# PSUM bank layout for the group-mean columns and the other small statistics results in a two-pass GroupNorm, quantised 1x1 convolution and residual kernel

A Trainium2 kernel in raw Bass, reviewed for correctness before it was run.

## The reference

~~~python
import numpy as np
import jax
import jax.numpy as jnp
def _softmax(x, axis=-1):
    return jax.nn.softmax(x, axis=axis)
def _gelu(x):
    return jax.nn.gelu(x, approximate=True)
def _silu(x):
    return jax.nn.silu(x)
def _sigmoid(x):
    return jax.nn.sigmoid(x)
def _layernorm(x, axis=-1, eps=1e-5):
    m = jnp.mean(x, axis=axis, keepdims=True)
    v = jnp.var(x, axis=axis, keepdims=True)
    return (x - m) / jnp.sqrt(v + eps)
def _scatter_add(tgt, idx, src, axis=0):
    return tgt.at[idx].add(src)
def _segment_sum(src, seg, n):
    return jax.ops.segment_sum(src, seg, n)
kernel_name = 'mk_conv_preact_d1_conv_nchw64_bc1bca'
def setup_inputs(seed: int = 0):
    np.random.seed(seed)
    _w = jnp.asarray
    def _rec_inputs():
        import jax
        import jax.numpy as jnp
        _gk = jax.random.key(seed)
        x = -7.109e-05 + 0.9999 * jax.random.normal(jax.random.fold_in(_gk, 1), (16, 64, 256, 256), jnp.float32)
        return x
    x = _rec_inputs()
    def _L0_conv_setup():
        import jax, jax.numpy as jnp
        import numpy as np
        EPS = 1e-08
        QMAX = 127.0
        def _act_quant(x):
            xc = jnp.clip(x, -8.0, 8.0)
            s = jnp.maximum(jnp.max(jnp.abs(jax.lax.stop_gradient(xc))), EPS) / QMAX
            x_int = jnp.clip(jnp.round(xc / s), -QMAX, QMAX)
            return xc + jax.lax.stop_gradient(x_int * s - xc)
        def _weight_quant(w):
            s = jnp.maximum(jnp.mean(jnp.abs(w), axis=(1, 2, 3), keepdims=True), EPS)
            w_q = jnp.clip(jnp.round(w / s), -1.0, 1.0)
            return w + jax.lax.stop_gradient(w_q * s - w)
        key = jax.random.key(seed)
        k1, k2 = jax.random.split(key)
        x = jax.random.normal(k1, (16, 64, 256, 256), dtype=jnp.float32)
        w = jax.random.normal(k2, (64, 64, 1, 1), dtype=jnp.float32) * np.sqrt(2.0 / 64.0)
        return {'x': x, 'weight': w}
    _L0_conv_all = _L0_conv_setup()
    _L0_conv_in = {k: v for k, v in _L0_conv_all.items() if k in ('weight', )}
    del _L0_conv_all
    return {
        "x": x,
        "L0_conv_weight": _L0_conv_in["weight"],
    }
def reference(x, L0_conv_weight):
    import jax
    import jax.numpy as jnp
    def _L0_conv_ref(x, weight):
        import jax, jax.numpy as jnp
        import numpy as np
        EPS = 1e-08
        QMAX = 127.0
        def _act_quant(x):
            xc = jnp.clip(x, -8.0, 8.0)
            s = jnp.maximum(jnp.max(jnp.abs(jax.lax.stop_gradient(xc))), EPS) / QMAX
            x_int = jnp.clip(jnp.round(xc / s), -QMAX, QMAX)
            return xc + jax.lax.stop_gradient(x_int * s - xc)
        def _weight_quant(w):
            s = jnp.maximum(jnp.mean(jnp.abs(w), axis=(1, 2, 3), keepdims=True), EPS)
            w_q = jnp.clip(jnp.round(w / s), -1.0, 1.0)
            return w + jax.lax.stop_gradient(w_q * s - w)
        xq = _act_quant(x)
        wq = _weight_quant(weight)
        return jax.lax.conv_general_dilated(xq, wq, window_strides=(1, 1), padding=((0, 0), (0, 0)), lhs_dilation=(1, 1), rhs_dilation=(1, 1), dimension_numbers=('NCHW', 'OIHW', 'NCHW'), feature_group_count=1)
    def _gn(v, G=32, eps=1e-5):
        B_, C_, H_, W_ = v.shape
        g = v.reshape(B_, G, C_ // G, H_, W_)
        m = jnp.mean(g, axis=(2, 3, 4), keepdims=True)
        s = jnp.var(g, axis=(2, 3, 4), keepdims=True)
        return ((g - m) / jnp.sqrt(s + eps)).reshape(v.shape)
    def _ln_c(v, eps=1e-6):
        m = jnp.mean(v, axis=1, keepdims=True)
        s = jnp.var(v, axis=1, keepdims=True)
        return (v - m) / jnp.sqrt(s + eps)
    def _ln_t(v, eps=1e-5):
        m = jnp.mean(v, axis=-1, keepdims=True)
        s = jnp.var(v, axis=-1, keepdims=True)
        return (v - m) / jnp.sqrt(s + eps)
    def _to_tokens(v):
        B_, C_, H_, W_ = v.shape
        return v.reshape(B_, C_, H_ * W_).transpose(0, 2, 1)
    def _from_tokens(t, like):
        B_, C_, H_, W_ = like.shape
        return t.transpose(0, 2, 1).reshape(B_, C_, H_, W_)
    x = x + _L0_conv_ref(_gn(x), L0_conv_weight)
    return x
_drawn_inputs = setup_inputs
def setup_inputs(seed=0):
    import zlib
    import numpy as np
    out = dict(_drawn_inputs(seed))
    spreads = {}
    factors = {}
    for name, (base, spread) in spreads.items():
        noise = np.random.default_rng([zlib.crc32(name.encode()), seed]).standard_normal(out[name].shape)
        drawn = base * np.exp(spread * noise) if base else spread * noise
        out[name] = jnp.asarray(drawn.astype(out[name].dtype))
    for name, factor in factors.items():
        out[name] = (out[name] * factor).astype(out[name].dtype)
    return out
~~~

## The kernel before

This version failed with a data race:

~~~text
PsumBankConflict: PSUM bank conflict (core 0): DVE READ(product) and the earlier PE WRITE(product) both use PSUM bank 0, partitions 0-31, and nothing orders them: the earlier instruction is PE instruction #4 and engine DVE is only synchronized with PE instructions through #3. Two engines may not access one 2048-byte PSUM bank within the same 32-partition quadrant at the same time, reads included and whether or not their bytes overlap (here partitions 0-127 on PE and 0-127 on DVE): the bank is one single-ported RAM per partition and the hardware does not arbitrate. On trn2 the NEFF runs to completion and NRT reports TRAINIUM_NC_ERROR_TYPE_PSUM_COLLISION (NRT_EXEC_COMPLETED_WITH_ERR, code 1004), a colliding read can return corrupted data and a colliding Activation or DVE write is mostly dropped; measured for every pairing of a PE write, an Activation read or write and a DVE read or write in one block, clean across quadrants and across banks. Order the two with a semaphore wait, or put them on different banks. (neuron-cc's scheduler fences such pairs, in a pass concourse does not run; Tile serializes the accesses to each PSUM bank.)
Prior Instruction I-1656 :  PE Matmult wait:S[act_summed]>=R[PE_tmp_1653] out=[dt.float32@product_set+1:[[4096, 128], [1, 1]]] in=[dt.float32@act_sums_set+1:[[8, 128], [1, 1]], dt.float32@neg_mean_of_set:[[128, 128], [1, 128]]] start_tensor_calc=True stop_tensor_calc=False tile_size=(128, 128) tile_position=(0, 0) 
[cut]
~~~

~~~python
from contextlib import ExitStack
import concourse.bass as bass
from concourse import mybir
ALU = mybir.AluOpType
ACT = mybir.ActivationFunctionType
AX_X = mybir.AxisListType.X
F32 = mybir.dt.float32
BF16 = mybir.dt.bfloat16
P = 128
COLS = 4096
SLOTS = 8
BANK = 512
HALF = COLS // 2
GROUPS_NORM = 32
GN_EPS = 1e-5
QUANT_EPS = 1e-8
QMAX = 127.0
CLIP = 8.0
ROUND = 1.5 * 2**23
RELOAD_LAG = 3
PAIRED = 1088
def preact_quant_conv_kernel(nc: bass.Bass, x: bass.AP, weight: bass.AP, out: bass.AP):
    B, C, H, W = x.shape
    PIX = H * W
    CO = weight.shape[0]
    assert CO == C and 2 * C == P and P % C == 0
    group_size = (C // GROUPS_NORM) * PIX
    GP = group_size // COLS
    GC = P // GP
    CHUNKS = B * C * PIX // (P * COLS)
    TURNS = CHUNKS // SLOTS
    TILES = B * C // P
    TC = PIX // COLS
    CH_G = C // GROUPS_NORM
    KC = P // (CH_G * GC)
    assert GP == 32 and GC == 4 and CHUNKS == TILES * KC == TILES * TC and TC % SLOTS == 0
    x_flat = x.rearrange("b c h w -> (b c h w)")
    x_groups = x_flat.rearrange("(k p f) -> k p f", p=P, f=COLS)
    x_rows = x_flat.rearrange("(t p c f) -> t c p f", t=TILES, p=P, f=COLS)
    out_rows = out.rearrange("b c h w -> (b c h w)").rearrange("(t p c f) -> t c p f", t=TILES, p=P, f=COLS)
    w_rows = weight.rearrange("o i a b -> o (i a b)")
    with ExitStack() as ctx:
        def sb(name, shape, dt=F32):
            return ctx.enter_context(nc.sbuf_tensor(name, shape, dt))
        def sem(name):
            return ctx.enter_context(nc.semaphore(name))
        ring = sb("ring", [P, SLOTS, COLS])
        levels = sb("levels", [P, 2, COLS])
        rounded = sb("rounded", [P, 2, COLS], BF16)
        clipped = sb("clipped", [P, 2, COLS], BF16)
        act_junk = [levels[:, 0, b * HALF:b * HALF + COLS - 2 * PAIRED] for b in range(2)]
        dve_junk = [levels[:, 1, b * HALF:b * HALF + PAIRED] for b in range(2)]
        act_sums = sb("act_sums", [P, SLOTS])
        dve_sums = sb("dve_sums", [P, SLOTS])
        group_stats = sb("group_stats", [P, 2, CHUNKS])
        square_sums = sb("square_sums", [P, CHUNKS])
        square_maxs = sb("square_maxs", [P, CHUNKS])
        var_eps = sb("var_eps", [P, CHUNKS])
        std = sb("std", [P, CHUNKS])
        work = sb("work", [P, 2, CHUNKS])
        largest = sb("largest", [P, 1])
        peak = sb("peak", [1, 2])
        amax = sb("amax", [P, 8])
        act_affine = sb("act_affine", [P, 2, TILES])
        tile_affine = sb("tile_affine", [P, 2, 1])
        out_scale = sb("out_scale", [P, 1])
        w_wide = sb("w_wide", [P, P])
        w_small = sb("w_small", [P, 4])
        w_below = sb("w_below", [P, P])
        w_tern = sb("w_tern", [P, P], BF16)
        w_lhsT = sb("w_lhsT", [P, P], BF16)
        ident = sb("ident", [P, P])
        ident_bf = sb("ident_bf", [P, P], BF16)
        neg_mean_of = sb("neg_mean_of", [P, P])
        ones_row = sb("ones_row", [1, P])
        pick = clipped[:, :, :].rearrange("p b n -> p (b n)").bitcast(F32)[:, 0:KC * (P + GC * CH_G)]
        product = ctx.enter_context(nc.psum_tensor("product", [P, 2, HALF], F32))
        means_ps = product[:, 0, 0:SLOTS]
        w_ps = product[:, 0, BANK:BANK + P]
        var_ps = product[:, 0, 2 * BANK:2 * BANK + CHUNKS]
        row_ps = product[0:1, 0, 3 * BANK:3 * BANK + P]
        peak_ps = product[:, 1, 0:1]
        picked_ps = product[:, 1, BANK:BANK + 2 * TILES].rearrange("p (s t) -> p s t", s=2)
        w_cleared = sem("w_cleared")
        w_loaded = sem("w_loaded")
        zeroed = sem("zeroed")
        consts_ready = sem("consts_ready")
        w_tern_ready = sem("w_tern_ready")
        w_transposed = sem("w_transposed")
        w_lhsT_ready = sem("w_lhsT_ready")
        loaded = [sem(f"loaded{s}") for s in range(SLOTS)]
        act_summed = sem("act_summed")
        dve_summed = sem("dve_summed")
        mean_made = sem("mean_made")
        mean_kept = sem("mean_kept")
        squared = sem("squared")
        maxed = sem("maxed")
        var_made = sem("var_made")
        var_kept = sem("var_kept")
        std_guess = sem("std_guess")
        rstd_kept = sem("rstd_kept")
        picked = sem("picked")
        rows_maxed = sem("rows_maxed")
        row_turned = sem("row_turned")
        peak_kept = sem("peak_kept")
        peak_spread = sem("peak_spread")
        amax_guess = sem("amax_guess")
        quant_ready = sem("quant_ready")
        vec_step = sem("vec_step")
        tile_affine_set = sem("tile_affine_set")
        scaled = sem("scaled")
        round_done = sem("round_done")
        clip_done = sem("clip_done")
        multiplied = sem("multiplied")
        combined = sem("combined")
        stored = [sem(f"stored{s}") for s in range(SLOTS)]
        block = ctx.enter_context(nc.Block())
        @block.sync
        def _(sp):
            for s in range(SLOTS):
                sp.dma_start(ring[:, s, :], x_groups[s]).then_inc(loaded[s], 16)
            with sp.Fori(1, TURNS) as turn:
                for s in range(SLOTS):
                    sp.wait_ge(maxed, turn * SLOTS + (s - SLOTS + 1))
                    sp.dma_start(ring[:, s, :], x_groups[turn * SLOTS + s]).then_inc(loaded[s], 16)
            for s in range(SLOTS):
                sp.wait_ge(maxed, CHUNKS - SLOTS + s + 1)
                sp.dma_start(ring[:, s, :], x_rows[0, s]).then_inc(loaded[s], 16)
            def row_tile(t, first=False, last=False):
                for c in range(TC):
                    s = c % SLOTS
                    sp.wait_ge(combined, t * (2 * TC) + 2 * (c + 1))
                    sp.dma_start(out_rows[t, c], ring[:, s, :]).then_inc(stored[s], 16)
                    n = c - RELOAD_LAG + SLOTS
                    if (first and n < SLOTS) or (last and n >= TC):
                        continue
                    s = n % SLOTS
                    sp.wait_ge(stored[s], t * (16 * TC // SLOTS) + 16 * (n // SLOTS))
                    src = x_rows[t, n] if n < TC else x_rows[t + 1, n - TC]
                    sp.dma_start(ring[:, s, :], src).then_inc(loaded[s], 16)
            row_tile(0, first=True)
            with sp.Fori(1, TILES - 1) as t:
                row_tile(t)
            row_tile(TILES - 1, last=True)
            for s in range(SLOTS):
                sp.wait_ge(stored[s], 16 * CHUNKS // SLOTS)
        @block.gpsimd
        def _(pool):
            pool.memset(w_wide[:, :], 0.0).then_inc(w_cleared, 1)
            pool.memset(ident[:, :], 0.0).then_inc(zeroed, 1)
            pool.memset(ident_bf[:, :], 0.0).then_inc(zeroed, 1)
            pool.memset(pick, 0.0).then_inc(zeroed, 1)
            pool.wait_ge(zeroed, 3)
            for m in (ident, ident_bf):
                pool.affine_select(out=m[:, :], in_=m[:, :], compare_op=ALU.not_equal, fill=1.0, base=0,
                                   pattern=[[-1, P]], channel_multiplier=1).then_inc(consts_ready, 1)
            step = P + CH_G * GC
            spots = pick.rearrange("p (k n) -> p k n", n=step)[:, :, 0:CH_G * GC]
            spots = spots.rearrange("p k (j e) -> p k j e", e=CH_G)
            pool.affine_select(out=spots, in_=spots, compare_op=ALU.not_equal, fill=1.0, base=0,
                               pattern=[[0, KC], [-GP, GC], [0, CH_G]], channel_multiplier=1).then_inc(consts_ready, 1)
        CONSTS = 2 + 1 + 1 + GC
        @block.scalar
        def _(act):
            act.wait_ge(w_cleared, 1)
            for b in range(2):
                rows = slice(b * C, (b + 1) * C)
                act.dma_start(w_wide[rows, rows], w_rows).then_inc(w_loaded, 16)
            def row_sums(s, loads):
                act.wait_ge(loaded[s], loads)
                nc.scalar.activation(act_junk[s % 2], ring[:, s, 2 * PAIRED:COLS], ACT.Copy,
                                     accum_out=act_sums[:, s:s + 1]).then_inc(act_summed, 1)
            def squares(s, k):
                act.wait_ge(mean_kept, k + 1)
                nc.scalar.activation(ring[:, s, :], ring[:, s, :], ACT.Square,
                                     bias=group_stats[:, 0, bass.ds(k, 1)],
                                     accum_out=square_sums[:, bass.ds(k, 1)]).then_inc(squared, 1)
            row_sums(0, 16)
            def turn_of_ring(turn, last=False):
                for s in range(SLOTS):
                    if s + 1 < SLOTS:
                        row_sums(s + 1, turn * 16 + 16)
                    elif not last:
                        row_sums(0, turn * 16 + 32)
                    squares(s, turn * SLOTS + s)
            with act.Fori(0, TURNS - 1) as turn:
                turn_of_ring(turn)
            turn_of_ring(TURNS - 1, last=True)
            act.wait_ge(var_kept, 1)
            nc.scalar.activation(std[:, :], var_eps[:, :], ACT.Sqrt).then_inc(std_guess, 1)
            act.wait_ge(peak_spread, 1)
            nc.scalar.activation(amax[:, 0:1], peak_ps, ACT.Sqrt).then_inc(amax_guess, 1)
            act.wait_ge(quant_ready, 1)
            def row_tile(t, first=False):
                nc.scalar.activation(tile_affine[:, :, :], act_affine[:, :, bass.ds(t, 1)],
                                     ACT.Copy).then_inc(tile_affine_set, 1)
                act.wait_ge(tile_affine_set, t + 1)
                for c in range(TC):
                    s = c % SLOTS
                    act.wait_ge(loaded[s], t * (16 * TC // SLOTS) + 16 * (TURNS + c // SLOTS + 1))
                    if not (first and c < 2):
                        act.wait_ge(round_done, t * TC + (c - 1))
                    nc.scalar.activation(levels[:, c % 2, :], ring[:, s, :], ACT.Identity,
                                         bias=tile_affine[:, 1, :],
                                         scale=tile_affine[:, 0, :]).then_inc(scaled, 1)
            row_tile(0, first=True)
            with act.Fori(1, TILES) as t:
                row_tile(t)
        @block.vector
        def _(dve):
            steps = [0]
            def then(instruction):
                steps[0] += 1
                instruction.then_inc(vec_step, 1)
                dve.wait_ge(vec_step, steps[0])
            nc.vector.memset(ones_row[:, :], 1.0).then_inc(consts_ready, 1)
            then(nc.vector.memset(neg_mean_of[:, :], 0.0))
            for g in range(GC):
                rows = slice(g * GP, (g + 1) * GP)
                nc.vector.memset(neg_mean_of[rows, rows], -1.0 / group_size).then_inc(consts_ready, 1)
            dve.wait_ge(w_loaded, 32)
            then(nc.vector.tensor_reduce(w_small[:, 0:1], w_wide[:, :], AX_X, ALU.add,
                                         apply_absolute_value=True))
            then(nc.vector.tensor_scalar(w_small[:, 1:2], w_small[:, 0:1], 1.0 / C, QUANT_EPS, ALU.mult, ALU.max))
            then(nc.vector.tensor_scalar(w_small[:, 2:3], w_small[:, 1:2], 0.5, None, ALU.mult))
            then(nc.vector.tensor_scalar(w_small[:, 3:4], w_small[:, 1:2], -0.5, None, ALU.mult))
            then(nc.vector.tensor_scalar(w_below[:, :], w_wide[:, :], w_small[:, 3:4], None, ALU.is_lt))
            nc.vector.scalar_tensor_tensor(w_tern[:, :], w_wide[:, :], w_small[:, 2:3], w_below[:, :],
                                           ALU.is_gt, ALU.subtract).then_inc(w_tern_ready, 1)
            dve.wait_ge(w_transposed, 1)
            nc.vector.tensor_copy(w_lhsT[:, :], w_ps).then_inc(w_lhsT_ready, 1)
            def row_sums(s, loads):
                dve.wait_ge(loaded[s], loads)
                nc.vector.scalar_tensor_tensor(dve_junk[s % 2], ring[:, s, 0:PAIRED], 0.0, ring[:, s, PAIRED:2 * PAIRED],
                                               ALU.add, ALU.add,
                                               accum_out=dve_sums[:, s:s + 1]).then_inc(dve_summed, 1)
            def keep_mean(s, k):
                dve.wait_ge(mean_made, k + 1)
                nc.vector.tensor_copy(group_stats[:, 0, bass.ds(k, 1)], means_ps[:, s:s + 1]).then_inc(mean_kept, 1)
            def maxima(s, k):
                dve.wait_ge(squared, k + 1)
                nc.vector.tensor_reduce(square_maxs[:, bass.ds(k, 1)], ring[:, s, :], AX_X, ALU.max).then_inc(maxed, 1)
            row_sums(0, 16)
            row_sums(1, 16)
            keep_mean(0, 0)
            def turn_of_ring(turn, last=False):
                for s in range(SLOTS):
                    k = turn * SLOTS + s
                    if not (last and s + 2 >= SLOTS):
                        row_sums((s + 2) % SLOTS, turn * 16 + 16 * (1 + (s + 2) // SLOTS))
                    if not (last and s + 1 >= SLOTS):
                        keep_mean((s + 1) % SLOTS, k + 1)
                    maxima(s, k)
            with dve.Fori(0, TURNS - 1) as turn:
                turn_of_ring(turn)
            turn_of_ring(TURNS - 1, last=True)
            half_rstd = group_stats[:, 1, :]
            dve.wait_ge(var_made, 1)
            nc.vector.tensor_scalar(var_eps[:, :], var_ps, -1.0, GN_EPS, ALU.mult, ALU.add).then_inc(var_kept, 1)
            dve.wait_ge(std_guess, 1)
            then(nc.vector.reciprocal(work[:, 0, :], std[:, :]))
            then(nc.vector.tensor_tensor(work[:, 1, :], work[:, 0, :], var_eps[:, :], ALU.mult))
            then(nc.vector.tensor_tensor(work[:, 0, :], work[:, 1, :], std[:, :], ALU.add))
            nc.vector.reciprocal(half_rstd, work[:, 0, :]).then_inc(rstd_kept, 1)
            dve.wait_ge(rstd_kept, 1)
            then(nc.vector.tensor_tensor(work[:, 0, :], square_maxs[:, :], half_rstd, ALU.mult))
            then(nc.vector.tensor_tensor(work[:, 1, :], work[:, 0, :], half_rstd, ALU.mult))
            nc.vector.tensor_reduce(largest[:, :], work[:, 1, :], AX_X, ALU.max).then_inc(rows_maxed, 1)
            dve.wait_ge(row_turned, 1)
            then(nc.vector.tensor_reduce(peak[:, 0:1], row_ps, AX_X, ALU.max))
            then(nc.vector.tensor_scalar(peak[:, 0:1], peak[:, 0:1], 4.0, CLIP * CLIP, ALU.mult, ALU.min))
            nc.vector.tensor_scalar(peak[:, 1:2], peak[:, 0:1], QUANT_EPS * QUANT_EPS, None,
                                    ALU.max).then_inc(peak_kept, 1)
            dve.wait_ge(amax_guess, 1)
            then(nc.vector.reciprocal(amax[:, 1:2], amax[:, 0:1]))
            then(nc.vector.tensor_tensor(amax[:, 2:3], amax[:, 1:2], peak_ps, ALU.mult))
            then(nc.vector.tensor_tensor(amax[:, 3:4], amax[:, 2:3], amax[:, 0:1], ALU.add))
            then(nc.vector.reciprocal(amax[:, 4:5], amax[:, 3:4]))
            then(nc.vector.tensor_scalar(amax[:, 5:6], amax[:, 4:5], 4.0 * QMAX, None, ALU.mult))
            dve.wait_ge(picked, 1)
            then(nc.vector.tensor_scalar(act_affine[:, 0, :], picked_ps[:, 1, :], amax[:, 5:6], None, ALU.mult))
            then(nc.vector.tensor_tensor(act_affine[:, 1, :], act_affine[:, 0, :], picked_ps[:, 0, :], ALU.mult))
            nc.vector.tensor_scalar(out_scale[:, :], amax[:, 3:4], 0.5 / QMAX, w_small[:, 1:2],
                                    ALU.mult, ALU.mult).then_inc(quant_ready, 1)
            dve.wait_ge(quant_ready, 1)
            def quantise(b, k, first=False):
                dve.wait_ge(scaled, k + 1)
                nc.vector.tensor_scalar(rounded[:, b, :], levels[:, b, :], ROUND, -ROUND,
                                        ALU.add, ALU.add).then_inc(round_done, 1)
                dve.wait_ge(round_done, k + 1)
                if not first:
                    dve.wait_ge(multiplied, k * 2 - 2)
                nc.vector.tensor_scalar(clipped[:, b, :], rounded[:, b, :], QMAX, -QMAX,
                                        ALU.min, ALU.max).then_inc(clip_done, 1)
            def combine(s, k):
                for h in range(2):
                    cols = slice(h * HALF, (h + 1) * HALF)
                    dve.wait_ge(multiplied, k * 2 + h + 1)
                    nc.vector.scalar_tensor_tensor(ring[:, s, cols], product[:, h, :], out_scale[:, :],
                                                   ring[:, s, cols], ALU.mult, ALU.add).then_inc(combined, 1)
            quantise(0, 0, first=True)
            def row_tile(t, first=False, last=False):
                for c in range(TC):
                    k = t * TC + c
                    if not (last and c + 1 == TC):
                        quantise((c + 1) % 2, k + 1, first=first and c < 1)
                    combine(c % SLOTS, k)
            row_tile(0, first=True)
            with dve.Fori(1, TILES - 1) as t:
                row_tile(t)
            row_tile(TILES - 1, last=True)
        @block.tensor
        def _(pe):
            pe.wait_ge(consts_ready, CONSTS)
            pe.wait_ge(w_tern_ready, 1)
            pe.matmul(w_ps, w_tern[:, :], ident_bf[:, :], start=True, stop=True).then_inc(w_transposed, 1)
            def mean(s, k):
                out_col = means_ps[:, s:s + 1]
                pe.wait_ge(act_summed, k + 1)
                pe.matmul(out_col, neg_mean_of[:, :], act_sums[:, s:s + 1], start=True, stop=False)
                pe.wait_ge(dve_summed, k + 1)
                pe.matmul(out_col, neg_mean_of[:, :], dve_sums[:, s:s + 1],
                          start=False, stop=True).then_inc(mean_made, 1)
            with pe.Fori(0, TURNS) as turn:
                for s in range(SLOTS):
                    mean(s, turn * SLOTS + s)
            pe.wait_ge(squared, CHUNKS)
            pe.matmul(var_ps, neg_mean_of[:, :], square_sums[:, :], start=True, stop=True).then_inc(var_made, 1)
            pe.wait_ge(rstd_kept, 1)
            stats = group_stats[:, :, :].rearrange("p s (t k) -> p s t k", k=KC)
            for k in range(KC):
                mm = pe.matmul(picked_ps, pick[:, k * P:(k + 1) * P], stats[:, :, :, k],
                               start=(k == 0), stop=(k == KC - 1))
            mm.then_inc(picked, 1)
            pe.wait_ge(rows_maxed, 1)
            pe.matmul(row_ps, largest[:, :], ident[:, :], start=True, stop=True).then_inc(row_turned, 1)
            pe.wait_ge(peak_kept, 1)
            pe.matmul(peak_ps, ones_row[:, :], peak[:, 1:2], start=True, stop=True).then_inc(peak_spread, 1)
            pe.wait_ge(w_lhsT_ready, 1)
            pe.wait_ge(quant_ready, 1)
            def row_tile(t, first=False):
                for c in range(TC):
                    k = t * TC + c
                    pe.wait_ge(clip_done, k + 1)
                    for h in range(2):
                        if not (first and c == 0):
                            pe.wait_ge(combined, k * 2 + (h - 1))
                        for n in range(HALF // BANK):
                            col = h * HALF + n * BANK
                            mm = pe.matmul(product[:, h, n * BANK:(n + 1) * BANK], w_lhsT[:, :],
                                           clipped[:, c % 2, col:col + BANK], start=True, stop=True)
                        mm.then_inc(multiplied, 1)
            row_tile(0, first=True)
            with pe.Fori(1, TILES) as t:
                row_tile(t)
_INS = ['x', 'L0_conv_weight']
_OUTS = [((16, 64, 256, 256), 'float32')]
def kernel(**inputs):
    import numpy as _np
    import concourse.bacc as _bacc
    from concourse import mybir as _mybir
    from concourse.bass_utils import run_bass_kernel_spmd as _run
    nc = _bacc.Bacc("TRN2", target_bir_lowering=False, num_devices=1)
    arrays, args = {}, []
    for name in _INS:
        a = _np.ascontiguousarray(inputs[name])
        arrays[f"in_{name}_dram"] = a
        args.append(nc.dram_tensor(f"in_{name}_dram", a.shape, _mybir.dt.from_np(a.dtype), kind="ExternalInput").ap())
    for i, (shape, dtype) in enumerate(_OUTS):
        dt = _mybir.dt.from_np(_np.dtype(dtype))
        args.append(nc.dram_tensor(f"out_{i}_dram", shape, dt, kind="ExternalOutput").ap())
    preact_quant_conv_kernel(nc, *args)
    r = _run(nc, [arrays], core_ids=[0])
    return r.results[0]["out_0_dram"]
~~~

## The change

The kernel first streams x through an eight-slot ring to get each group's mean, variance and peak, then streams it again to normalise, quantise, convolve with ternary weights and add the residual. The change gives each ring slot's mean column its own PSUM bank, so TensorE can write the next chunk's mean while VectorE copies out the previous one. The weight transpose, variance, picked statistics, row maximum and peak are moved to banks that are idle when each is needed.

~~~diff
--- before.py
+++ after.py
@@ -74,14 +74,15 @@
         neg_mean_of = sb("neg_mean_of", [P, P])
         ones_row = sb("ones_row", [1, P])
         pick = clipped[:, :, :].rearrange("p b n -> p (b n)").bitcast(F32)[:, 0:KC * (P + GC * CH_G)]
         product = ctx.enter_context(nc.psum_tensor("product", [P, 2, HALF], F32))
-        means_ps = product[:, 0, 0:SLOTS]
-        w_ps = product[:, 0, BANK:BANK + P]
-        var_ps = product[:, 0, 2 * BANK:2 * BANK + CHUNKS]
-        row_ps = product[0:1, 0, 3 * BANK:3 * BANK + P]
-        peak_ps = product[:, 1, 0:1]
-        picked_ps = product[:, 1, BANK:BANK + 2 * TILES].rearrange("p (s t) -> p s t", s=2)
+        banks = product[:, :, :].rearrange("p h (b n) -> p (h b) n", n=BANK)
+        means_ps = [banks[:, s, 0:1] for s in range(SLOTS)]
+        w_ps = banks[:, SLOTS - 1, 0:P]
+        var_ps = banks[:, 0, 0:CHUNKS]
+        picked_ps = banks[:, 1, 0:2 * TILES].rearrange("p (s t) -> p s t", s=2)
+        row_ps = banks[0:1, 2, 0:P]
+        peak_ps = banks[:, 3, 0:1]
         w_cleared = sem("w_cleared")
         w_loaded = sem("w_loaded")
         zeroed = sem("zeroed")
         consts_ready = sem("consts_ready")
@@ -235,9 +236,9 @@
                                                ALU.add, ALU.add,
                                                accum_out=dve_sums[:, s:s + 1]).then_inc(dve_summed, 1)
             def keep_mean(s, k):
                 dve.wait_ge(mean_made, k + 1)
-                nc.vector.tensor_copy(group_stats[:, 0, bass.ds(k, 1)], means_ps[:, s:s + 1]).then_inc(mean_kept, 1)
+                nc.vector.tensor_copy(group_stats[:, 0, bass.ds(k, 1)], means_ps[s]).then_inc(mean_kept, 1)
             def maxima(s, k):
                 dve.wait_ge(squared, k + 1)
                 nc.vector.tensor_reduce(square_maxs[:, bass.ds(k, 1)], ring[:, s, :], AX_X, ALU.max).then_inc(maxed, 1)
             row_sums(0, 16)
@@ -314,9 +315,9 @@
             pe.wait_ge(consts_ready, CONSTS)
             pe.wait_ge(w_tern_ready, 1)
             pe.matmul(w_ps, w_tern[:, :], ident_bf[:, :], start=True, stop=True).then_inc(w_transposed, 1)
             def mean(s, k):
-                out_col = means_ps[:, s:s + 1]
+                out_col = means_ps[s]
                 pe.wait_ge(act_summed, k + 1)
                 pe.matmul(out_col, neg_mean_of[:, :], act_sums[:, s:s + 1], start=True, stop=False)
                 pe.wait_ge(dve_summed, k + 1)
                 pe.matmul(out_col, neg_mean_of[:, :], dve_sums[:, s:s + 1],
~~~

## The check

The check is the build for the chip, then a run in the instruction-level simulator with its race detector on. The run must end, and the outputs must be finite and agree with the reference within bounds. The ways it can end:

A. it passes
B. a data race: two accesses to the same memory (SBUF, PSUM or DRAM) that nothing orders, a PSUM bank conflict among them
C. a semaphore race: a wait that different increments can meet, or an increment or clear that is not ordered with a wait and can change what the wait sees
D. deadlock or hang: instructions wait on each other for ever, whether the build finds the cycle, the simulator stops, or the run times out
E. NaN or inf turns up in an output or on the way
F. wrong values: finite, but they differ from the reference by more than the check allows
G. a read of memory that was never written or still holds another tile's data, or an access out of bounds
H. the build refuses the kernel: no space, an operand or instruction that the hardware rules do not allow, or a check of the builder such as low-precision accumulation
I. the chip stops the program with an error

## The review, before the run

Sizes: CHUNKS=128, TURNS=16, TILES=8, TC=16, KC=16. `product` is 16 KiB per partition, exactly 8 banks. `"p h (b n) -> p (h b) n"` merges strides 2048 and 512 (count 4) evenly, so `banks[:, s]` is bank s.

**Mean banks, highest risk.** PE writes bank k%8 and DVE reads it after `dve.wait_ge(mean_made, k + 1)`. PE may run on into chunk k+1, but that is another bank. Bank reuse is k against k-8. ACT's order is rs0, rs1, sq0, rs2, sq1, and so on, so `act_summed` reaches k+1 only after `squares(k-2)`. That one waited for `mean_kept` >= k-1, so `keep_mean(k-8)` has finished before PE's first matmul of chunk k.

**Bank 7, weights then mean 7.** DVE copies `w_ps` before its first `row_sums`. PE reaches mean(7) only after mean(6) waited for `dve_summed` >= 7. Ordered.

**Banks 0 to 3, statistics.**
- `var_ps` follows `pe.wait_ge(squared, CHUNKS)`, which implies all 128 means were kept.
- `picked_ps` follows `rstd_kept`, which comes after DVE's read of `var_ps`.
- `row_ps` is read between `row_turned` and `peak_kept`.
- `peak_ps` is read by ACT, then by DVE after `amax_guess`, so the two readers never overlap.
- The convolution waits for `quant_ready`, after all these reads.

**Convolution halves.** For half h, PE waits for `combined` >= 2k+h-1, which is the combine of the same half in chunk k-1. DVE waits for `multiplied` >= 2k+h+1. Banks 0–3 and 4–7 alternate safely.

**Ring and DMA counts.** Pass one makes 16 loads per slot (256). Pass two's first wait is 16*17=272, then 32 per tile. Reload n=c+5 waits for `stored` >= 32t+16*(n//8), which is the store of chunk c-3 in that slot. The first tile skips n<8 and the last skips n>=16. The final wait is 256 = 16 stores × 16. Only one load or store per slot semaphore is in flight. Chunk c+1 is loaded before SP blocks on `combined` for chunk c, so there is no cycle.

**Pass-one progress.** DVE issues row sums k+2, mean k+1, maximum k; ACT issues sums k+1, squares k. Each wait depends on earlier work, and the final turn drops the missing chunks consistently.

**Reused SBUF.**
- The junk halves alternate, and the `mean_made`/`mean_kept` chains order each reuse.
- `pick` aliases `clipped`; DVE waits for `picked` before the first clip.
- `levels` is guarded by `round_done` >= k-1 and `clipped` by `multiplied` >= 2k-2.
- `rounded` is covered by the previous combine's wait.
- `square_maxs` is read after `std_guess`, which depends on a later DVE instruction than the last maximum.

**Same-engine write after read.** At each new tile ACT overwrites `tile_affine` with no wait on its own last `scaled` increment. The earlier activation reads it as scale and bias. The engine is strict FIFO, so reads precede the later write. The read after the write does wait on `tile_affine_set`. This place deserves the least trust.

**Indexing.** Ones sit at row 32j, column 136k+2j+e. The window starting at 128k puts them at output row 8k+2j+e, with no spill from k±1. Row p of tile t therefore takes chunk 16t+p//8 and group (p%8)//2, matching the layout.

**Numerics.** `half_rstd` is 1/(2·std) after a Newton step. The scale is half_rstd·2·127/a, the bias scale·(-mean), and the output scale a/127·w_scale. The peak is capped at 64 before the root, matching the clip at 8. Rounding through 1.5·2^23 gives integers up to 127, exact in bf16. Occasional tie flips cost about 0.006 per output.

**Uninitialised reads.** Every PSUM column read is written by a group with `start=True`. `pick` and `w_wide` are zeroed first. Accumulator outputs cover each column read.

**Space and legality.** SBUF is about 200 KiB per partition. Only views changed, and each matmul output stays in one bank.

Chances: A 0.82, B 0.06, C 0.01, D 0.02, E 0.01, F 0.05, G 0.01, H 0.015, I 0.005.

Forecast: A.

## The result

The version failed with a data race.

~~~text
RaceCondition: Single-core race (core 0)
WRITE(tile_affine) without proper synchronization with prior op READ(tile_affine) which is Activation instruction #277, but this WRITE is only synchronized with Activation instructions through #275.
Prior Instruction I-688 : ACT Activation wait:S[round_done]>=14 out=[dt.float32@levels_set+4096:[[8192, 128], [1, 4096]]] in=[dt.float32@ring_set+28672:[[32768, 128], [1, 4096]], dt.float32@tile_affine_set+1:[[2, 128], [1, 1]], dt.float32@tile_affine_set:[[2, 128], [1, 1]], 0] func=ActivationFunctionType.Identity  update:S[scaled]++1
Current Instruction I-698 : ACT Activation out=[dt.float32@tile_affine_set:[[2, 128], [1, 2]]] in=[dt.float32@act_affine_set:R[Activation_tmp_696][[16, 128], [8, 2]], 0, 1, 0] func=ActivationFunctionType.Copy  update:S[tile_affine_set]++1
~~~

## The repair

A later version passed the same check. Against the failing version:

~~~diff
--- before.py
+++ after.py
@@ -62,7 +62,7 @@
         peak = sb("peak", [1, 2])
         amax = sb("amax", [P, 8])
         act_affine = sb("act_affine", [P, 2, TILES])
-        tile_affine = sb("tile_affine", [P, 2, 1])
+        tile_affine = sb("tile_affine", [P, TC // SLOTS, 2, 1])
         out_scale = sb("out_scale", [P, 1])
         w_wide = sb("w_wide", [P, P])
         w_small = sb("w_small", [P, 4])
@@ -193,17 +193,19 @@
             nc.scalar.activation(amax[:, 0:1], peak_ps, ACT.Sqrt).then_inc(amax_guess, 1)
             act.wait_ge(quant_ready, 1)
             def row_tile(t, first=False):
-                nc.scalar.activation(tile_affine[:, :, :], act_affine[:, :, bass.ds(t, 1)],
-                                     ACT.Copy).then_inc(tile_affine_set, 1)
-                act.wait_ge(tile_affine_set, t + 1)
                 for c in range(TC):
+                    h = c // SLOTS
+                    if c % SLOTS == 0:
+                        nc.scalar.activation(tile_affine[:, h, :, :], act_affine[:, :, bass.ds(t, 1)],
+                                             ACT.Copy).then_inc(tile_affine_set, 1)
+                        act.wait_ge(tile_affine_set, t * (TC // SLOTS) + (h + 1))
                     s = c % SLOTS
                     act.wait_ge(loaded[s], t * (16 * TC // SLOTS) + 16 * (TURNS + c // SLOTS + 1))
                     if not (first and c < 2):
                         act.wait_ge(round_done, t * TC + (c - 1))
                     nc.scalar.activation(levels[:, c % 2, :], ring[:, s, :], ACT.Identity,
-                                         bias=tile_affine[:, 1, :],
-                                         scale=tile_affine[:, 0, :]).then_inc(scaled, 1)
+                                         bias=tile_affine[:, h, 1, :],
+                                         scale=tile_affine[:, h, 0, :]).then_inc(scaled, 1)
             row_tile(0, first=True)
             with act.Fori(1, TILES) as t:
                 row_tile(t)
~~~

## Which parts matter

Each of these was run through the same check:

- only the part of the repair at lines 65 to 65 (from `tile_affine = sb("tile_affine", [P, 2, 1])`) of the failing version: was refused by the build ("AssertionError: activation free size mismatch: AP[0] has 4 elements per partition, AP[1] has 2 elements per partition /   line 373, in kernel: preact_quant_conv_kernel(nc, *args) /   line 164, in preact_quant_conv_kernel: @block.scalar")
- only the part of the repair at lines 196 to 200 (from `nc.scalar.activation(tile_affine[:, :, :], act_affine[:, :, bass.ds(t,`) of the failing version: was refused by the build ("IndexError: too many indices for AP: access pattern is 3-dimensional, but 4 were indexed /   line 375, in kernel: preact_quant_conv_kernel(nc, *args) /   line 164, in preact_quant_conv_kernel: @block.scalar")
- the repair without its part at lines 65 to 65 (from `tile_affine = sb("tile_affine", [P, 2, 1])`) of the failing version: was refused by the build ("IndexError: too many indices for AP: access pattern is 3-dimensional, but 4 were indexed /   line 375, in kernel: preact_quant_conv_kernel(nc, *args) /   line 164, in preact_quant_conv_kernel: @block.scalar")
- the repair without its part at lines 196 to 200 (from `nc.scalar.activation(tile_affine[:, :, :], act_affine[:, :, bass.ds(t,`) of the failing version: was refused by the build ("AssertionError: activation free size mismatch: AP[0] has 4 elements per partition, AP[1] has 2 elements per partition /   line 373, in kernel: preact_quant_conv_kernel(nc, *args) /   line 164, in preact_quant_conv_kernel: @block.scalar")
- the repair without its part at lines 205 to 206 (from `bias=tile_affine[:, 1, :],`) of the failing version: was refused by the build ("AssertionError: activation bias must be a scalar (free_size=1), got 2 /   line 375, in kernel: preact_quant_conv_kernel(nc, *args) /   line 164, in preact_quant_conv_kernel: @block.scalar")

## Why

The fault lies in ScalarE's second-pass `row_tile`, in lines the change did not touch. `tile_affine` is one buffer, `[P, 2, 1]`. Each tile begins with `nc.scalar.activation(tile_affine[:, :, :], act_affine[:, :, bass.ds(t, 1)], ACT.Copy)`, and the sixteen chunk activations then read it as `bias=tile_affine[:, 1, :]` and `scale=tile_affine[:, 0, :]`. The wait `act.wait_ge(tile_affine_set, t + 1)` orders the copy before the reads. No wait stands between the last reads of one tile and the copy of the next.

The message places the pair. The prior instruction waits for `round_done` >= 14, writes the second half of `levels` and reads `ring` at offset 28672, which is 7*4096, slot 7. In `t * TC + (c - 1)` the value 14 is t=0, c=15. The current instruction takes its `act_affine` column from a register, so it is the copy in the `act.Fori(1, TILES)` body; as the next copy after tile 0 it is trip t=1.

"Only synchronized through #275" follows from the waits. The last `round_done` wait ScalarE passes before that copy is the 14 at c=15. VectorE raises `round_done` to 14 when it rounds chunk 13, after `dve.wait_ge(scaled, k + 1)` with k=13. ScalarE's activation for c=13 is therefore proven complete. The one for c=14 is not, nor the one for c=15, which lies two after c=13 as #277 lies two after #275. Counting two DMA starts, 256 first-pass activations, two square roots, one copy and sixteen chunks also gives #277 for c=15. The race check did not count program order on ScalarE as order, so the copy raced with the reads of c=15.

The version before had the same lines, but its run stopped at the PSUM bank conflict in the mean columns. With one bank per slot that conflict did not come back, and the run reached the second pass.

The repair gives `tile_affine` a further dimension, after the partitions, of `TC // SLOTS` = 2. The copy is made at c=0 into half 0 and at c=8 into half 1, and chunks read `tile_affine[:, h, ...]`.

- Half 0, tile t, c=0: its last reader is chunk 7 of tile t-1. The wait at c=15 of that tile covers `scaled` through chunk 13.
- Half 1, tile t, c=8: its last reader is chunk 15 of tile t-1. The wait at c=7 of tile t is `round_done` >= 16t+6, which covers chunks through 16t+5. The last reader is chunk 16t-1.

Both overwrites now follow reads that a semaphore has shown complete. This is a real ordering, not a silencing of the check. The wait becomes `t * (TC // SLOTS) + (h + 1)` because there are two copies per tile, 16 in all; the old `t + 1` would be met too early from the second copy of tile 0 on (not run).

All three parts of the repair belong together. Every partial version shown was refused by the build for a shape or indexing mismatch. Those runs show that the parts depend on one another, but say nothing on which of them removes the race.

A smaller repair that fits the same reasoning is `act.wait_ge(scaled, t * TC)` before the copy (not run). It would make ScalarE wait for its own previous activations at each tile. The evidence does not settle whether it passes.

## On a chip

Harm on a chip is not shown. The Trainium skill's PSUM page calls ScalarE's queue strict FIFO, while its ScalarE page says back-to-back ACTIVATEs overlap by about 93 ns, so queue order alone does not prove that the earlier one has finished. The stale results the skill reports within one engine are for a read after a write; nothing shown measures a write after a read of a scale or bias operand.

## The review in hindsight

The review found the exact place and called it the one that "deserves the least trust", yet forecast A and gave B 0.06. The step that went wrong is "The engine is strict FIFO, so reads precede the later write." It took issue order for an ordering the race check would accept, and did not test that against the code.

Two things in the code spoke against it. The kernel waits on its own ScalarE copy with `act.wait_ge(tile_affine_set, t + 1)`, so it does not rely on program order there. And the waits before the overwrite could have been counted: at c=15, `round_done` >= t*16+14 proves `scaled` only through chunk 13, which leaves chunks 14 and 15 as open readers. The review used that same `round_done` lag to clear `levels`, but did not apply it to `tile_affine`.

Its account of the mean banks held: the earlier bank conflict did not come back, and the later version passed with the same layout.

## What to carry to other kernels

When an engine overwrites a small buffer that its own earlier instructions read as a scale or bias, look for a semaphore wait that proves the last reader complete; the race check here did not accept program order on ScalarE. Find the last wait before the overwrite, count which instruction it proves finished, and compare that with the last reader. Where the wait lags by a few instructions, alternating two buffers so that reuse falls further back than the lag can give a real ordering; count it for each buffer, and recount the waits that order each buffer's write before its reads. After one reported race is fixed, check the code beyond the point where the earlier run stopped as if it had never been run.
